# A change to a kernel

A Trainium2 kernel in raw Bass. Each change is traced through the code before it is run; then its result is given, and at the end why.

## The inputs

The reference program's inputs, by name, type and shape:

~~~text
L0_attn_resid: float32 [2, 1024, 128]
L0_attn_norm_w: float32 [128]
L0_attn_skip_w: float32 [256, 128]
L0_attn_in_w: float32 [256, 128]
L0_attn_conv_w: float32 [256, 1, 4]
L0_attn_conv_b: float32 [256]
L0_attn_Wd1: float32 [64, 256]
L0_attn_Wd2_w: float32 [256, 64]
L0_attn_Wd2_b: float32 [256]
L0_attn_WB: float32 [16, 256]
L0_attn_WC: float32 [16, 256]
L0_attn_A_log: float32 [256, 16]
L0_attn_W_D: float32 [256]
L0_attn_out_w: float32 [128, 256]
L0_ffn_Wqkv: float32 [6, 128, 3072]
L0_ffn_q_scale: float32 [6, 64]
L0_ffn_k_scale: float32 [6, 64]
L0_ffn_Wo: float32 [6, 1024, 128]
L0_ffn_ln_g: float32 [6, 128]
L0_ffn_ln_b: float32 [6, 128]
L0_ffn_W1: float32 [6, 128, 682]
L0_ffn_b1: float32 [6, 682]
L0_ffn_W2: float32 [6, 341, 128]
L0_ffn_b2: float32 [6, 128]
L0_c: float32 [2, 128]
L0_wmod: float32 [128, 768]
~~~

## The kernel

This version passes the check below. Parts that the changes do not touch are left out, as marked.

~~~python
from contextlib import ExitStack
import numpy as np
import concourse.bass as bass
from concourse import mybir
F32 = mybir.dt.float32
BF16 = mybir.dt.bfloat16
ALU = mybir.AluOpType
ACT = mybir.ActivationFunctionType
AX = mybir.AxisListType
P = 128
B, L, D = 2, 1024, 128
T = B * L
TILES = T // P
CH = 512
NCH = T // CH
E, N, DDELTA, DCONV = 256, 16, 64, 4
HALVES = E // P
EPS = 1e-5
DEPTH, HEADS, DH, WIN = 6, 16, 64, 32
INNER = HEADS * DH
PAIRS = HEADS // 2
STEP = 256
# ... lines 23 to 29 stand in the diff
FAR = 1e30
LN_SCALE = 2.0 ** 16
NVEC = 9
def wait(eng, sem, value):
    if isinstance(value, int) and value <= 0:
        return
    eng.wait_ge(sem, value)
def load_set(nc, act, k):
    act.add_instruction(mybir.InstLoadActFuncSet(name=nc.get_next_instruction_name(), act_func_set_id=k))
def bcast_last(ap, n):
    return ap.unsqueeze(len(ap.shape)).to_broadcast(list(ap.shape) + [n])
def mamba_block(nc, d, keep):
    with ExitStack() as ctx:
        def sb(name, shape, dt=F32):
            return ctx.enter_context(nc.sbuf_tensor(name, shape, dt))
        def sem(name):
            return ctx.enter_context(nc.semaphore(name))
        XT, XRES, XS, MOD, ident, ones, epsc = (keep[k] for k in ("XT", "XRES", "XS", "MOD", "ident", "ones", "epsc"))
        W, QKS, QK4, TC, TS, MASKB, identb = (keep[k] for k in ("W", "QKS", "QK4", "TC", "TS", "MASKB", "identb"))
        ps = keep["ps"]
# ... lines 50 to 52 left out
        XC = sb("XC", [P, HALVES, T])
# ... lines 54 to 65 left out
        cols = sb("cols", [P, HALVES, 3])
# ... lines 67 to 73 left out
        HC = [scr[:, 8, :], scr[:, 9, :]]
        AEP = ps[:, 0:2, :].rearrange("p a b -> p (a b)")
        B_rows = nc.dram_tensor("B_rows", (N, T), F32).ap()
# ... lines 77 to 82 left out
        MASK = scr[:, 4, 0:4 * P]
# ... lines 84 to 101 left out
        y_d, y_g, o_ps, o_h, x_new = (sem(k) for k in ("y_d", "y_g", "o_ps", "o_h", "x_new"))
# ... lines 103 to 105 left out
        ld_qks, ld_tab, ld_w0, ld_mask, q4, tabs, s_half = (
            sem("t0_" + k) for k in ("ld_qks", "ld_tab", "ld_w", "ld_mask", "q4", "tabs", "s_half"))
# ... lines 108 to 116 left out
        def _(sp):
# ... lines 118 to 121 left out
            for dst, src in ((norm_w[:], d["norm_w"]), (w_in[:], d["in_wT"]), (w_tap[:], d["conv_rows"]),
                             (w_skip[:], d["skip_wT"])):
                sp.dma_start(dst, src).then_inc(ld_in, 16)
            for dst, src in ((cols[:], d["cols"]), (w_cat[:], d["w_cat"]), (w_d2[:], d["Wd2T"]),
                             (a_log[:], d["A_log"]), (w_out[:], d["out_wT"])):
                sp.dma_start(dst, src).then_inc(ld_w, 16)
            sp.dma_start(QKS[:], d["qks"]).then_inc(ld_qks, 16)
            sp.dma_start(MASK, d["mask"]).then_inc(ld_mask, 16)
            def fetch(b, n, k):
                src = B_rows[bass.ds(n, 1), b * L:(b + 1) * L].to_broadcast([P, L])
                sp.dma_start(BQ[k], src).then_inc(b_in[k], 16)
# ... lines 133 to 167 left out
        def _(pe):
            def turn(c):
                pe.wait_ge(ld_x[c], 16)
                wait(pe, s_xt, c - 1)
                for k in range(CH // P):
                    mm = nc.tensor.transpose(ps[:, c % 2, k * P:(k + 1) * P], x_in[:, c * 4 + k, :], ident[:])
                mm.then_inc(s_xtp, 1)
# ... lines 175 to 186 left out
            def conv(c, h, bank):
                pe.wait_ge(xn, c + 1)
                for tap in range(DCONV):
                    mm = nc.tensor.matmul(ps[:, bank, :], w_tap[:, tap, h * P:(h + 1) * P], xn_cols(c, tap),
                                          start=(tap == 0), stop=(tap == DCONV - 1))
                mm.then_inc(conv_ps, 1)
# ... lines 193 to 195 left out
            def cat(c, bank):
                pe.wait_ge(xc, 2 * c + 2)
                for h in range(HALVES):
                    mm = nc.tensor.matmul(ps[0:DDELTA + 2 * N, bank, :], w_cat[:, h, :], chunk(XC[:, h, :], c),
                                          start=(h == 0), stop=(h == HALVES - 1))
                mm.then_inc(cat_ps, 1)
# ... lines 202 to 213 left out
            for j in range(6):
                mm = nc.tensor.matmul(ps[:, 7, j * B:(j + 1) * B], w_mod[:, j * D:(j + 1) * D], cT[:],
                                      start=True, stop=True)
            mm.then_inc(s_mod, 1)
# ... lines 218 to 269 left out
            def spread(b, n):
                wait(pe, hc, (b * N + n) * HALVES)
                row = ident[DDELTA:DDELTA + 2 * N, DDELTA + N + n:DDELTA + N + n + 1].to_broadcast([2 * N, P])
                for k in range(2):
                    mm = nc.tensor.matmul(ps[:, 2 + k, :], row,
                                          MID[DDELTA:DDELTA + 2 * N, b * L + k * CH:b * L + (k + 1) * CH],
                                          start=True, stop=True)
                mm.then_inc(c_ps, 1)
            def state(b, n, h, first=False, last=False):
# ... lines 279 to 281 left out
                for k in range(2):
                    mm = nc.tensor.matmul(ps[:, 4 + 2 * h + k, :], ident[:], HC[h][:, k * CH:(k + 1) * CH],
# ... lines 284 to 301 left out
            def out(c):
                pe.wait_ge(y_g, max(4, 2 * c + 2))
                for h in range(HALVES):
                    mm = nc.tensor.matmul(ps[:, c, :], w_out[:, h, :], chunk(XC[:, h, :], c),
# ... lines 306 to 328 left out
        def _(act):
# ... lines 330 to 343 left out
            def level(c):
                act.wait_ge(r_ps, c + 1)
                nc.scalar.activation(RMS[:, c, :], ps[:, 5, :], ACT.Ln, bias=epsc[:]).then_inc(r_ln, 1)
                act.wait_ge(r_ln, c + 1)
                nc.scalar.activation(RMS[:, c, :], RMS[:, c, :], ACT.Exp, scale=-0.5).then_inc(r_rstd, 1)
            def silu(c, h, bank):
                act.wait_ge(conv_ps, 2 * c + h + 1)
                nc.scalar.activation(chunk(XC[:, h, :], c), ps[:, bank, :], ACT.Silu,
                                     bias=cols[:, h, 0:1]).then_inc(xc, 1)
# ... lines 353 to 355 left out
            def middle(c, bank):
                act.wait_ge(cat_ps, c + 1)
                nc.scalar.copy(chunk(MID, c), ps[0:DDELTA + 2 * N, bank, :]).then_inc(mid, 1)
            def soft(c, banks):
                for h in range(HALVES):
                    n = 2 * c + h
                    act.wait_ge(dl_ps, n + 1)
                    nc.scalar.activation(SOFT[:, n, :], ps[:, banks[h], :], ACT.Abs,
                                         bias=cols[:, h, 1:2]).then_inc(sp_abs, 1)
                act.wait_ge(sp_abs, 2 * c + 2)
                both = SOFT[:, 2 * c:2 * c + 2, :]
                nc.scalar.activation(both, both, ACT.Exp, scale=-1.0).then_inc(sp_exp, 1)
                act.wait_ge(sp_exp, c + 1)
                nc.scalar.activation(both, both, ACT.Ln, bias=1.0).then_inc(sp_ln, 1)
# ... lines 370 to 388 left out
            nc.scalar.activation(a_neg[:], a_log[:], ACT.Exp).then_inc(s_aexp, 1)
# ... lines 390 to 417 left out
            def decay(b, n, h):
                t = (b * N + n) * HALVES + h
                wait(act, scan, t)
                nc.scalar.activation(AEP, DL[:, h, b * L:(b + 1) * L], ACT.Exp,
                                     scale=a_neg[:, h, bass.ds(n, 1)]).then_inc(ae, 1)
# ... lines 423 to 433 left out
            def inverse2(c):
                act.wait_ge(v2_ps, c + 1)
                nc.scalar.activation(RST[:, c, :], ps[:, c, :], ACT.Ln, bias=epsc[:]).then_inc(lnv2, 1)
                act.wait_ge(lnv2, c + 1)
                nc.scalar.activation(RST[:, c, :], RST[:, c, :], ACT.Exp, scale=-0.5).then_inc(rstd2, 1)
            def upper(c):
                act.wait_ge(z2, c + 1)
                nc.scalar.activation(XS[0:D // 2, c // 2, PAD + (c % 2) * CH:PAD + (c % 2 + 1) * CH],
                                     CEN[0:D // 2, c, :], ACT.Identity, bias=MOD[0:D // 2, 3, c // 2:c // 2 + 1],
                                     scale=MOD[0:D // 2, 4, c // 2:c // 2 + 1]).then_inc(xs_ready, 1)
# ... lines 444 to 456 left out
        def _(dve):
# ... lines 458 to 460 left out
            def scaled(c):
                dve.wait_ge(rstd, c + 1)
                dve.wait_ge(sq, c + 1)
                nc.vector.tensor_tensor(CEN[:, c, :], CEN[:, c, :], RST[:, c, :], ALU.mult).then_inc(z, 1)
            def normed(c):
                dve.wait_ge(r_rstd, c + 1)
                dve.wait_ge(hh, c + 1)
                nc.vector.tensor_tensor(xn_cols(c), chunk(H1, c), RMS[:, c, :], ALU.mult).then_inc(xn, 1)
# ... lines 469 to 482 left out
            for i, j in enumerate((2, 5)):
                nc.vector.tensor_scalar(gtmp[:, i, 0, :], MOD[:, j, :], 0.0, 2.0, ALU.is_ge, ALU.mult).then_inc(s_modf, 1)
                nc.vector.scalar_tensor_tensor(gtmp[:, i, 1, :], MOD[:, j, :], -1.0, MOD[:, j, :],
                                               ALU.mult, ALU.max).then_inc(s_modf, 1)
# ... lines 487 to 489 left out
            for i, j in enumerate((2, 5)):
                nc.vector.scalar_tensor_tensor(MOD[:, j, :], gtmp[:, i, 0, :], -1.0, gtmp[:, i, 1, :],
                                               ALU.add, ALU.mult).then_inc(s_modf, 1)
            dve.wait_ge(s_aexp, 1)
            nc.vector.tensor_scalar(a_neg[:], a_neg[:], -1.0, None, ALU.mult).then_inc(s_aneg, 1)
            def relu(c, banks):
                for h in range(HALVES):
                    n = 2 * c + h
                    dve.wait_ge(sp_abs, n + 1)
                    nc.vector.tensor_scalar(chunk(DL[:, h, :], c), ps[:, banks[h], :], cols[:, h, 1:2], 0.0,
# ... lines 500 to 515 left out
            dve.wait_ge(s_half, 1)
            def do_scan(b, n, h):
# ... lines 518 to 521 left out
                nc.vector.tensor_tensor_scan(HS[h], AEP, DU[h], 0.0, ALU.mult, ALU.add).then_inc(scan, 1)
            def do_hc(b, n, h):
# ... lines 524 to 527 left out
                nc.vector.tensor_tensor(HC[h], HS[h], ps[:, 2:4, :].rearrange("p a b -> p (a b)"),
                                        ALU.mult).then_inc(hc, 1)
            for b in range(B):
# ... lines 531 to 542 left out
                for h in range(HALVES):
                    dve.wait_ge(yacc, (b + 1) * N * HALVES - 1 + h)
                    v = XC[:, h, b * L:(b + 1) * L]
                    nc.vector.scalar_tensor_tensor(v, v, cols[:, h, 2:3],
                                                   ps[:, 4 + 2 * h:6 + 2 * h, :].rearrange("p a b -> p (a b)"),
                                                   ALU.mult, ALU.add).then_inc(y_d, 1)
            def residual(c):
                dve.wait_ge(o_ps, c + 1)
                nc.vector.tensor_tensor(chunk(H1, c), chunk(H1, c), ps[:, c, :], ALU.add).then_inc(o_h, 1)
                dve.wait_ge(o_h, c + 1)
                nc.vector.scalar_tensor_tensor(chunk(XRES, c), chunk(H1, c), modcol(2, c // 2), chunk(XT, c),
                                               ALU.mult, ALU.add).then_inc(x_new, 1)
# ... lines 555 to 560 left out
            def scaled2(c):
                dve.wait_ge(rstd2, c + 1)
                dve.wait_ge(sq2, c + 1)
                nc.vector.tensor_tensor(CEN[:, c, :], CEN[:, c, :], RST[:, c, :], ALU.mult).then_inc(z2, 1)
# ... lines 565 to 578 left out
        def _(pool):
            nc.gpsimd.memset(ident[:], 0.0).then_inc(s_id0, 1)
            pool.wait_ge(s_id0, 1)
            nc.gpsimd.affine_select(out=ident[:], in_=ident[:], compare_op=ALU.not_equal, fill=1.0, base=0,
# ... lines 583 to 586 left out
            nc.gpsimd.memset(XS[:, :, 0:PAD + 1], 0.0).then_inc(s_pads, 1)
            pool.wait_ge(ld_in, 64)
            nc.gpsimd.tensor_scalar(w_in[:], w_in[:], norm_w[:, 0:1], None, ALU.mult).then_inc(s_fold, 1)
            nc.gpsimd.tensor_scalar(w_skip[:], w_skip[:], norm_w[:, 0:1], None, ALU.mult).then_inc(s_taps, 1)
            pool.wait_ge(s_fold, 1)
            pool.wait_ge(s_pads, 2)
            nc.gpsimd.tensor_tensor(w_tap[:], w_tap[:], w_in[:].unsqueeze(1).to_broadcast([P, DCONV, E]),
                                    ALU.mult).then_inc(s_taps, 1)
            pool.wait_ge(s_modf, 2)
            for c in range(NCH):
                pool.wait_ge(z, c + 1)
                nc.gpsimd.tensor_scalar(chunk(H1, c), CEN[:, c, :], modcol(1, c // 2), modcol(0, c // 2),
# ... lines 599 to 606 stand in the diff
            def drives(c, h):
                if h == 0:
                    pool.wait_ge(delta, c + 1)
                    pool.wait_ge(r_ps, NCH)
                u = U[:, h, c * CH:(c + 1) * CH]
                nc.gpsimd.tensor_tensor(u, DL[:, h, c * CH:(c + 1) * CH], XC[:, h, c * CH:(c + 1) * CH],
                                        ALU.mult).then_inc(u_done, 1)
            def scale_table(k):
# ... lines 615 to 618 left out
                nc.gpsimd.tensor_tensor(piece, piece, QK4[:].rearrange("p x h d -> p (x h d)"), ALU.mult).then_inc(tabs, 1)
            def drive(b, m, k, h):
# ... lines 621 to 624 left out
                nc.gpsimd.tensor_tensor(DU[h], U[:, h, b * L:(b + 1) * L], BQ[k], ALU.mult).then_inc(du, 1)
            def gate(c, h):
# ... lines 627 to 629 left out
                nc.gpsimd.tensor_tensor(v, v, chunk(SK[:, h, :], c), ALU.mult).then_inc(y_g, 1)
# ... lines 631 to 659 left out
            for c in range(NCH):
                pool.wait_ge(z2, c + 1)
                lo = PAD + 1 + (c % 2) * CH
                nc.gpsimd.tensor_scalar(XS[D // 2:D, c // 2, lo:lo + CH], CEN[D // 2:D, c, :],
                                        MOD[D // 2:D, 4, c // 2:c // 2 + 1], MOD[D // 2:D, 3, c // 2:c // 2 + 1],
                                        ALU.mult, ALU.add).then_inc(xs_ready, 1)
def transformer_block(nc, d, keep):
    with ExitStack() as ctx:
        def sb(name, shape, dt=F32):
            return ctx.enter_context(nc.sbuf_tensor(name, shape, dt))
        def sem(name):
            return ctx.enter_context(nc.semaphore(name))
        XT, XRES, XS, MOD, ident, ones, epsc = (keep[k] for k in ("XT", "XRES", "XS", "MOD", "ident", "ones", "epsc"))
        W, QKS, QK4, MASKB, identb = (keep[k] for k in ("W", "QKS", "QK4", "MASKB", "identb"))
        ps = keep["ps"]
# ... lines 675 to 678 left out
        TC = keep["TC"] + [sb("TC1", [P, L // P, 2 * P])]
        TS = keep["TS"] + [sb("TS1", [P, L // P, 2 * P])]
        lnb = sb("lnb", [P, 1])
        QKT = sb("QKT", [P, 2, PAD + L])
        V = sb("V", [P, 16, 4, DH + 1])
# ... lines 684 to 686 left out
        HID = sb("HID", [P, 2, 3, CH])
        SQ = sb("SQ", [P, 2, 8, DH])
        PC = sb("PC", [P, 2, 8, DH])
        PS = sb("PS", [P, 2, 8, DH])
        QK = sb("QK", [P, 2, 8, DH])
        SS = sb("SS", [P, 2, 16])
        RN = sb("RN", [P, 2, 16])
        MN = sb("MN", [P, 2, 4])
        PR = sb("PR", [P, 2, 2, P])
        PT = sb("PT", [P, 2, 2, P])
        RC = sb("RC", [P, 2, 4])
        ON = sb("ON", [P, 2, 4, DH])
        DG = sb("DG", [P, B, P])
# ... lines 700 to 704 left out
        v_sh = [sem("v_sh%d" % k) for k in range(4)]
        (qk_ps, v_ps, sq, v_cp, ss, ssm, lns, rn, prods, rot, qk, qkT_ps, qkT, s_ps, mn, pr, pT_ps, pT, o_ps,
         rc, on, oT_ps, oT) = (sem("a_" + k) for k in (
             "qk_ps", "v_ps", "sq", "v_cp", "ss", "ssm", "lns", "rn", "prods", "rot", "qk", "qkT_ps", "qkT", "s_ps",
             "mn", "pr", "pT_ps", "pT", "o_ps", "rc", "on", "oT_ps", "oT"))
        (q4, tabs, wo_ps, x1, mean_ps, cen, fsq, var_ps, lnv, rstd, z, xg, gate_ps, gel, up_ps, hid, w2_ps, x2) = (
            sem("f_" + k) for k in (
                "q4", "tabs", "wo_ps", "x1", "mean_ps", "cen", "sq", "var_ps", "lnv", "rstd", "z", "xg", "gate_ps",
                "gel", "up_ps", "hid", "w2_ps", "x2"))
        fT_ps, fcp, s_dg = (sem(k) for k in ("fT_ps", "fcp", "s_dg"))
        stored = [sem("stored%d" % c) for c in range(NCH)]
# ... lines 716 to 724 stand in the diff
            return m // PHASE % B, m // (2 * PHASE), m % PHASE // 4, m % 4, m % 2
        def x_cols(b, c):
            return XS[:, b, PAD + c * CH:PAD + (c + 1) * CH]
        def x_halves(b, c):
            lo = PAD + c * CH
            return (slice(0, D // 2), XS[0:D // 2, b, lo:lo + CH]), (slice(D // 2, D), XS[D // 2:D, b, lo + 1:lo + 1 + CH])
# ... lines 731 to 746 left out
        def _(sp):
            def load_pair(l, i):
                sp.dma_start(W[:, i, :, :], qkv_dram[l, :, i]).then_inc(w_pair[i], 16)
# ... lines 750 to 760 left out
            for part in range(2):
                for m, (lo_, size) in enumerate(MT):
# ... lines 763 to 769 left out
            for n in range(DRAIN):
                u, t = n % PHASE, n // PHASE - 1 if n < NSTEPS else -1
                if n < NSTEPS:
                    b, l, i, s, par = place(n)
                    sp.wait_ge(v_cp, n + 1)
                    if n >= 4:
                        sp.wait_ge(v_sh[n % 4], 32 * (n // 4))
                    k0 = 2 * (n % 8)
                    k1 = k0 + 1 if s == 0 else k0
                    sp.dma_start(V[WIN:P, k0:k0 + 2, 2:4, :], V[0:P - WIN, k0:k0 + 2, 0:2, :]).then_inc(v_sh[n % 4], 16)
                    sp.dma_start(V[0:WIN, k1:k0 + 2, 2:4, :], V[P - WIN:P, k1 - 1:k0 + 1, 0:2, :]).then_inc(v_sh[n % 4], 16)
# ... lines 781 to 788 left out
                if t >= 1 and t % 2 == 1 and t < 2 * DEPTH - 1:
                    l = t // 2 + 1
                    if u == U_WO[1] + 1:
# ... lines 792 to 794 left out
                    if u == U_FFN + 1:
# ... lines 796 to 810 left out
            for k in range(4):
                sp.wait_ge(v_sh[k], 8 * NSTEPS)
# ... lines 813 to 815 left out
            sp.wait_ge(w_2, 32 * DEPTH)
        def window(slot, quad):
            return quad // 2 * 4 + slot * 2 + quad % 2
        spread_tiles = [(0, 0), (1, 2), (0, 1), (1, 3), (0, 2), (1, 0), (0, 3), (1, 1)]
# ... lines 820 to 893 stand in the diff
            def project(n):
                if n >= NSTEPS:
                    return
                b, l, i, s, par = place(n)
                if s == 0 and b == 0:
                    wait(pe, w_pair[i], 16 * l)
                if s % 2 == 0 and i == 0 and l > 0:
                    pe.wait_ge(x2, 2 * (n // PHASE - 2) + s // 2 + 1)
# ... lines 902 to 915 stand in the diff
                if not 0 <= m < NSTEPS:
# ... lines 917 to 928 stand in the diff
                                      stop=(k == PAIRS - 1), skip_group_check=True)
                if k == PAIRS - 1:
                    mm.then_inc(wo_ps, 1)
            def out_proj(t, c):
# ... lines 933 to 935 left out
                pe.wait_ge(oT, PHASE * (t + 1) - 2 + 2 * c)
# ... lines 937 to 964 left out
            def w2_product(t, c):
                for m, (m0, size) in enumerate(MT):
                    mm = nc.tensor.matmul(ps[:, w2_bank(t, c), :], W2[0:size, m, :], HID[0:size, c, m, :],
                                          start=(m == 0), stop=(m == 2))
                mm.then_inc(w2_ps, 1)
            def feed_forward(t, n):
# ... lines 971 to 974 left out
                wait(pe, qkT, min(n - 3, NSTEPS))
# ... lines 976 to 991 left out
            def out_rows(b, c, bank):
                for k in range(4):
                    cols = slice((2 * b + c) * CH + k * P, (2 * b + c) * CH + (k + 1) * P)
                    nc.tensor.matmul(ps[:, bank, k * P:(k + 1) * P], XRES[:, cols], ident[:], start=True, stop=False)
                    mm = nc.tensor.matmul(ps[:, bank, k * P:(k + 1) * P], XT[:, cols], DG[:, b, :], start=False, stop=True)
                mm.then_inc(fT_ps, 1)
            for n in range(DRAIN):
# ... lines 999 to 1009 stand in the diff
                        if u == U_WO[c]:
                            out_proj(t, c)
                        if u == U_MEAN[c]:
                            mean(t, c)
                        if u == U_VAR[c]:
                            var(t, c)
                    if u == U_FFN:
# ... lines 1017 to 1019 left out
                for c, k in early_wo.get(n - NSTEPS, ()):
                    pe.wait_ge(oT, PHASE * LAST + 4 * k + 2 + 2 * c)
# ... lines 1022 to 1029 left out
            pe.wait_ge(oT, NSTEPS)
# ... lines 1031 to 1034 left out
            pe.wait_ge(qkT, NSTEPS)
# ... lines 1036 to 1061 left out
            for c in range(2):
                pe.wait_ge(x2, 2 * LAST + c + 1)
                if c == 0:
                    pe.wait_ge(on, NSTEPS)
                    pe.wait_ge(v_cp, NSTEPS)
                    pe.wait_ge(pT, NSTEPS)
                out_rows(1, c, 5 + c)
        @block.scalar
        def _(act):
# ... lines 1071 to 1078 stand in the diff
                act.wait_ge(lns, p + 1)
# ... lines 1080 to 1108 stand in the diff
                    return
                b, l, i, s, par = place(m)
                act.wait_ge(qkT_ps, m + 1)
                wait(act, s_ps, m - 2)
                c0 = PAD + s * STEP
                nc.scalar.copy(QKT[:, :, c0:c0 + STEP], ps[:, 2, :].rearrange("p (x c) -> p x c", x=2)).then_inc(qkT, 1)
            def squares(n):
                if n >= NSTEPS:
                    return
                act.wait_ge(qk_ps, n + 1)
                wait(act, ss, n - 1)
                nc.scalar.activation(SQ[:, n % 2, :, :].rearrange("p a d -> p (a d)"), ps[:, n % 2, :],
                                     ACT.Square).then_inc(sq, 1)
            def copy_p(n):
                m = n - 6
                if not 0 <= m < NSTEPS:
# ... lines 1125 to 1131 stand in the diff
                act.wait_ge(v_ps, n + 1)
                if n < 6:
                    act.wait_ge(s_ones, 2)
# ... lines 1135 to 1141 stand in the diff
            def inverse(t, c):
                k0 = 2 * t + c
                act.wait_ge(var_ps, k0 + 1)
                nc.scalar.activation(DEV[:, c, :], ps[:, var_bank(t, c), :], ACT.Ln, bias=epsc[:]).then_inc(lnv, 1)
                act.wait_ge(lnv, k0 + 1)
                nc.scalar.activation(DEV[:, c, :], DEV[:, c, :], ACT.Exp, scale=-0.5).then_inc(rstd, 1)
            def gates(t, ks):
                if t == 0:
                    act.wait_ge(ld_vec, 16 * 7)
                for k in ks:
                    c, m = k // 3, k % 3
                    m0, size = MT[m]
                    act.wait_ge(gate_ps, 6 * t + k + 1)
                    wait(act, w2_ps, 2 * t)
                    nc.scalar.activation(HID[0:size, c, m, :], ps[0:size, gate_bank(t, k), :], ACT.Gelu,
# ... lines 1157 to 1182 stand in the diff
                            deviation(t, c)
                        if u == U_INV[c]:
                            inverse(t, c)
            def copy_rows(c):
                act.wait_ge(fT_ps, c + 1)
                nc.scalar.copy(OUT[:, 4 * c:4 * c + 4, :].rearrange("p k m -> p (k m)"), ps[:, 3 + c, :]).then_inc(fcp, 1)
# ... lines 1189 to 1194 left out
            load_set(nc, act, GELU)
            gates(LAST, range(6))
            copy_rows(2)
            copy_rows(3)
# ... lines 1199 to 1225 stand in the diff
                p, k = n // 2, n % 2
                dve.wait_ge(sq, n + 1)
                wait(dve, rn, p - 1)
                nc.vector.tensor_reduce(SS[:, p % 2, 8 * k:8 * k + 8], SQ[:, n % 2, :, :], AX.X, ALU.add).then_inc(ss, 1)
            def clamp_pair(n):
                p = n // 2 - 1
                if n % 2 or not 0 <= p < NSTEPS // 2:
                    return
                dve.wait_ge(ss, 2 * p + 2)
                nc.vector.tensor_scalar(SS[:, p % 2, :], SS[:, p % 2, :], 1e-24, None, ALU.max).then_inc(ssm, 1)
            def tables(n):
                m = n - 1
                if not 0 <= m < NSTEPS:
                    return
                b, l, i, s, par = place(m)
                if i == 0 and b == 0:
                    wait(dve, tabs, 8 * (l - 1) + 2 * s + 2)
                dve.wait_ge(sq, m + 1)
                wait(dve, rot, m - 1)
                src = ps[:, par, :].rearrange("p (k c) -> p k c", k=2)
                nc.vector.tensor_tensor(PC[:, par, :, :].rearrange("p (k a) d -> p k (a d)", k=2), src,
                                        TC[l % 2][:, 2 * s:2 * s + 2, :], ALU.mult)
                nc.vector.tensor_tensor(PS[:, par, :, :].rearrange("p (k a) d -> p k (a d)", k=2), src,
                                        TS[l % 2][:, 2 * s:2 * s + 2, :], ALU.mult).then_inc(prods, 1)
# ... lines 1250 to 1259 left out
            def hidden(t):
                for k in range(6):
# ... lines 1262 to 1265 left out
                    nc.vector.scalar_tensor_tensor(HID[0:size, c, m, :], ps[0:size, up_bank(t, k), :], vec(3 + m, t // 2, size),
                                                   HID[0:size, c, m, :], ALU.add, ALU.mult).then_inc(hid, 1)
# ... lines 1268 to 1277 left out
            def last_norm(c):
                k0 = 2 * LAST + c
                dve.wait_ge(rstd, k0 + 1)
                nc.vector.tensor_tensor(CEN[:, c, :], CEN[:, c, :], DEV[:, c, :], ALU.mult).then_inc(z, 1)
                dve.wait_ge(z, k0 + 1)
                nc.vector.tensor_scalar(CEN[:, c, :], CEN[:, c, :], vec(0, LAST // 2), vec(1, LAST // 2),
# ... lines 1284 to 1293 stand in the diff
                        if u == U_WO[c]:
                            add_attn(t, c)
                        if u == U_MEAN[c]:
                            centre(t, c)
                    if u == U_FFN:
# ... lines 1299 to 1308 left out
        def _(pool):
            nc.gpsimd.memset(VEC[:], 0.0).then_inc(s_vz, 1)
            nc.gpsimd.memset(V[:, :, :, DH:DH + 1], 1.0).then_inc(s_ones, 1)
            nc.gpsimd.memset(QKT[:, :, 0:PAD], 0.0).then_inc(s_ones, 1)
            pool.wait_ge(s_ones, 2)
            nc.gpsimd.memset(V[0:WIN, 0:16:8, 2:4, :], 0.0).then_inc(s_v0, 1)
            nc.gpsimd.memset(lnb[:], float(np.log(LN_SCALE) / 2)).then_inc(s_lnb, 1)
            for b in range(B):
                nc.gpsimd.tensor_scalar(DG[:, b, :], ident[:], MOD[:, 5, b:b + 1], None, ALU.mult).then_inc(s_dg, 1)
# ... lines 1318 to 1321 left out
            def scale_table(l, j):
# ... lines 1323 to 1326 left out
                nc.gpsimd.tensor_tensor(piece, piece, QK4[:].rearrange("p x h d -> p (x h d)").unsqueeze(1)
                                        .to_broadcast([P, 2, 2 * P]), ALU.mult).then_inc(tabs, 1)
            def rotate(n):
# ... lines 1330 to 1334 left out
                par, hd = m % 2, DH // 2
                nc.gpsimd.tensor_tensor(QK[:, par, :, 0:hd], PC[:, par, :, 0:hd], PS[:, par, :, hd:DH], ALU.add)
                nc.gpsimd.tensor_tensor(QK[:, par, :, hd:DH], PC[:, par, :, hd:DH], PS[:, par, :, 0:hd],
# ... lines 1338 to 1340 left out
                nc.gpsimd.tensor_tensor(QK[:, par, :, :], QK[:, par, :, :], bcast_last(RN[:, m // 2 % 2, 8 * par:8 * par + 8], DH),
                                        ALU.mult).then_inc(qk, 1)
            def scaled(t, c):
# ... lines 1344 to 1349 left out
                nc.gpsimd.tensor_tensor(CEN[:, c, :], CEN[:, c, :], DEV[:, c, :], ALU.mult).then_inc(z, 1)
            def affine(t, c):
                k0 = 2 * t + c
                pool.wait_ge(z, k0 + 1)
                nc.gpsimd.tensor_scalar(CEN[:, c, :], CEN[:, c, :], vec(0, t // 2), vec(1, t // 2),
                                        ALU.mult, ALU.add).then_inc(xg, 1)
            for n in range(DRAIN):
                u, t = n % PHASE, n // PHASE - 1 if n < NSTEPS else -1
                b, l, i, s, par = place(n)
                rotate(n)
                if b == 1 and l + 1 < DEPTH and u >= U_TAB:
                    if u == U_TAB:
                        scale_rows(l + 1)
                    elif (u - U_TAB) % 2 == 0:
                        scale_table(l + 1, (u - U_TAB) // 2 - 1)
                if b == 0 and 0 < l < DEPTH and u == 1:
                    scale_table(l, 7)
                if t >= 0:
                    for c in range(2):
                        if u == U_Z[c]:
                            scaled(t, c)
                        if u == U_Z[c] + 1:
                            affine(t, c)
def adaln_kernel(nc, d):
    with ExitStack() as ctx:
        def sb(name, shape, dt=F32):
            return ctx.enter_context(nc.sbuf_tensor(name, shape, dt))
        keep = {
            "XT": sb("XT", [P, T]),
            "XRES": sb("XRES", [P, T]),
            "XS": sb("XS", [P, B, PAD + L + 1]),
            "MOD": sb("MOD", [P, 6, B]),
            "ident": sb("ident", [P, P]),
            "ones": sb("ones", [P, P]),
            "epsc": sb("epsc", [P, 1]),
            "W": sb("W", [P, PAIRS, 3, P]),
            "QKS": sb("QKS", [P, DEPTH, 2, DH]),
# ... lines 1387 to 1393 stand in the diff
        mamba_block(nc, d, keep)
        transformer_block(nc, d, keep)
def rotary_tables():
    half = np.arange(0, DH, 2, dtype=np.float32)
    inv_freq = (np.float32(1.0) / np.float32(10000.0) ** (half / np.float32(DH))).astype(np.float32)
    t = np.arange(L, dtype=np.float32)
    freqs = t[:, None] * inv_freq[None, :]
    base = ((half + np.float32(0.4 * DH)) / np.float32(1.4 * DH)).astype(np.float32)
    power = (t - L // 2) / (WIN // 2)
    scale = (base[None, :].astype(np.float64) ** power[:, None].astype(np.float64)).astype(np.float32)
    cos, sin = np.cos(freqs), np.sin(freqs)
    c2, s2 = np.concatenate([cos, cos], -1), np.concatenate([sin, -sin], -1)
    sc2 = np.concatenate([scale, scale], -1)
    out = []
    for tab in (c2, s2):
        qk = np.stack([tab * sc2 * np.float32(-np.sqrt(DH)), tab * (np.float32(1.0) / sc2)], 1)
        qk = np.repeat(qk[:, :, None, :], 2, axis=2).reshape(L // P, P, 4 * DH)
        out.append(np.ascontiguousarray(qk.transpose(1, 0, 2)).astype(np.float32))
    return out
def score_mask():
    q = np.arange(P)[:, None] % WIN
    c = np.arange(2 * WIN)[None, :]
    ok = (c >= q) & (c <= q + WIN)
    m = np.where(ok, 0.0, FAR).astype(np.float32)
    m = np.broadcast_to(m[:, None, None, None, :], (P, 2, 2, 2, 2 * WIN)).copy()
    m[0:WIN, 1, :, 0, 0:WIN] = FAR
    return m.reshape(P, -1)
def kernel(**inputs):
# ... lines 1422 to 1436 left out
    d = {
# ... lines 1438 to 1443 left out
        "cols": give("cols", np.concatenate([halves(m["conv_b"]), halves(m["Wd2_b"]), halves(m["W_D"])], 2)),
# ... lines 1445 to 1455 left out
        "qks": give("qks", np.broadcast_to(np.stack([f["q_scale"], f["k_scale"]], 1)[None], (P, DEPTH, 2, DH))),
# ... lines 1457 to 1464 left out
~~~

## The check

Each version is built for the chip and then run in the instruction-level simulator with its race detector on. The run must end, and the outputs must be finite and agree with the reference within bounds. A version can fail by a data race, a semaphore race, a deadlock, NaN or inf, wrong values, a read of memory that it has not written, or a refusal by the build. The simulator fills memory that was never written with NaN and refuses most reads of bytes that still belong to an earlier tile. The race detector takes semaphore waits and drains, with what follows from them, as order. Queue order serves between TensorE's matmuls and transposes, except in the row-tile case below; on another engine it does not order a compute instruction's write after an earlier compute instruction's read, whatever the distance. It also counts as data races, when nothing orders them, two engines on one PSUM bank and 32-partition quadrant, reads included; two matmuls from different row tiles of one tiling mode into one bank and quadrant; and two Pool instructions in which different Q7 cores both read or both write the same 16 partitions, the cores being counted from each operand's start partition. A wait on an engine's compute instruction covers its earlier compute instructions. Most reads of SBUF or PSUM bytes last written under another tensor's name are refused, padding included.

## Change 1, to the kernel above

~~~diff
--- before.py
+++ after.py
@@ -23,7 +23,7 @@
 PHASE = PAIRS * L // STEP
 NSTEPS = PHASE * B * 6
 EXP_LN, GELU, SILU = 6, 10, 18
-U_WO, U_MEAN, U_DEV, U_VAR, U_INV, U_Z, U_FFN, U_TAB = (6, 8), (7, 9), (8, 10), (10, 12), (11, 13), (12, 14), 16, 17
+U_WO, U_MEAN, U_DEV, U_VAR, U_INV, U_Z, U_FFN, U_TAB = (7, 9), (8, 10), (9, 11), (11, 13), (12, 14), (13, 15), 17, 17
 DI = int(D * 4 * 2 / 3)
 MT = [(0, 128), (128, 128), (256, DI - 256)]
 PAD = WIN
@@ -599,8 +599,9 @@
                                         ALU.mult, ALU.add).then_inc(hh, 1)
             pool.wait_ge(ld_mask, 16)
             pool.wait_ge(s_id, 1)
-            nc.gpsimd.tensor_copy(MASKB[:].rearrange("p f h c -> p (f h c)"), MASK).then_inc(s_half, 1)
-            nc.gpsimd.tensor_copy(identb[:], ident[:])
+            for f, first in enumerate((1, 0, 0)):
+                nc.gpsimd.tensor_copy(MASKB[:, f, :, :].rearrange("p h c -> p (h c)"), MASK[:, first * 2 * P:(first + 1) * 2 * P])
+            nc.gpsimd.tensor_copy(identb[:], ident[:]).then_inc(s_half, 1)
             pool.wait_ge(ld_qks, 16)
             for h in range(2):
                 nc.gpsimd.tensor_copy(QK4[:, :, h, :], QKS[:, 0, :, :]).then_inc(q4, 1)
@@ -716,9 +717,9 @@
         s_vz, s_ones, s_v0, s_lnb = (
             sem(k) for k in ("s_vz", "s_ones", "s_v0", "s_lnb"))
         LAST = 2 * DEPTH - 1
-        DRAIN = NSTEPS + 8
-        early_wo = {1: [(0, 0), (0, 1)], 2: [(0, 2)], 3: [(0, 3)], 4: [(0, 4), (0, 5)], 5: [(0, 6)],
-                    6: [(0, 7), (1, 0), (1, 1)]}
+        DRAIN = NSTEPS + 9
+        early_wo = {2: [(0, 0), (0, 1)], 3: [(0, 2)], 4: [(0, 3)], 5: [(0, 4), (0, 5)], 6: [(0, 6)],
+                    7: [(0, 7), (1, 0), (1, 1)]}
         qkv_dram = d["Wqkv"].rearrange("l p (t i m) -> l p i t m", t=3, i=PAIRS)
         wo_dram = d["Wo"].rearrange("l (i p) m -> l p i m", p=P)
         def place(m):
@@ -820,74 +821,81 @@
         @block.tensor
         def _(pe):
             def steady(n):
-                return 8 <= n < NSTEPS
+                return 10 <= n < NSTEPS
             def out_transposed(n):
-                m = n - 8
+                m = n - 9
                 if not 0 <= m < NSTEPS:
                     return
                 if not steady(n):
-                    wait(pe, pr, min(n - 5, NSTEPS))
+                    wait(pe, pr, min(n - 6, NSTEPS))
+                    wait(pe, mn, min(n - 6 + n % 2, NSTEPS))
                     wait(pe, oT, m)
                 pe.wait_ge(on, m + 1)
                 for k in range(2):
+                    if steady(n) and n % 2 == 1 and k == 1:
+                        pe.wait_ge(v_cp, n)
                     src = ON[:, m % 2, :, :].rearrange("p (k h) d -> p k (h d)", k=2)[:, k, :]
-                    mm = nc.tensor.transpose(ps[:, 3, (1 + k) * P:(2 + k) * P], src, ident[:])
+                    mm = nc.tensor.transpose(ps[:, 3, (2 + k) * P:(3 + k) * P], src, ident[:])
                 mm.then_inc(oT_ps, 1)
             def scores(n):
-                m = n - 5
-                if not 0 <= m < NSTEPS:
-                    return
-                b, l, i, s, par = place(m)
-                if m == 0:
+                if n % 2 or not 0 <= n - 6 < NSTEPS:
+                    return
+                if n == 6:
                     pe.wait_ge(s_ones, 2)
                 if not steady(n):
-                    wait(pe, pr, m)
-                    wait(pe, oT, m - 3)
-                    pe.wait_ge(qkT, m + 1)
+                    wait(pe, pr, n - 6)
+                    wait(pe, oT, min(n - 9, NSTEPS))
+                    pe.wait_ge(qkT, n - 4)
+                f = int(place(n - 6)[3] != 0)
                 for h in range(2):
+                    if h == 0:
+                        pe.wait_ge(v_cp, min(n, NSTEPS))
                     if steady(n) and h == 1:
-                        pe.wait_ge(v_sh[(n - 7) % 4], 32 * ((n - 7) // 4 + 1))
-                    nc.tensor.matmul(ps[:, 3 + h, 0:P], identb[:], MASKB[:, int(s == 0), h, :], start=True, stop=True)
+                        pe.wait_ge(v_sh[(n - 8) % 4], 32 * ((n - 8) // 4 + 1))
+                    nc.tensor.matmul(ps[:, 3 + h, 0:2 * P].rearrange("p (f c) -> p f c", f=2), identb[:],
+                                     MASKB[:, f:f + 2, h, :], start=True, stop=True)
                 if steady(n):
-                    pe.wait_ge(pT, n - 6)
-                for slot in range(2):
-                    for h, quad in spread_tiles:
-                        c0 = PAD + s * STEP + window(slot, quad) * WIN
-                        mm = nc.tensor.matmul(ps[32 * quad:32 * quad + 32, 3 + h, slot * DH:(slot + 1) * DH],
-                                              QKT[DH * h:DH * h + DH, 0, c0:c0 + WIN],
-                                              QKT[DH * h:DH * h + DH, 1, c0 - WIN:c0 + WIN],
-                                              start=False, stop=True, skip_group_check=True)
-                mm.then_inc(s_ps, 1)
+                    pe.wait_ge(v_sh[(n - 7) % 4], 32 * ((n - 7) // 4 + 1))
+                for m in (n - 6, n - 5):
+                    s = place(m)[3]
+                    for slot in range(2):
+                        for h, quad in spread_tiles:
+                            c0 = PAD + s * STEP + window(slot, quad) * WIN
+                            o0 = (m % 2) * P + slot * DH
+                            mm = nc.tensor.matmul(ps[32 * quad:32 * quad + 32, 3 + h, o0:o0 + DH],
+                                                  QKT[DH * h:DH * h + DH, 0, c0:c0 + WIN],
+                                                  QKT[DH * h:DH * h + DH, 1, c0 - WIN:c0 + WIN],
+                                                  start=False, stop=True, skip_group_check=True)
+                    mm.then_inc(s_ps, 1)
             def values(n):
-                m = n - 7
-                if not 0 <= m < NSTEPS:
+                if n % 2 or not 0 <= n - 8 < NSTEPS:
                     return
                 if not steady(n):
-                    pe.wait_ge(pT, m + 1)
-                    pe.wait_ge(v_sh[m % 4], 32 * (m // 4 + 1))
-                    wait(pe, on, m)
-                wait(pe, v_cp, min(n, NSTEPS))
-                for h in range(2):
-                    for slot, quad in spread_tiles:
-                        j = window(slot, quad)
-                        r = slice(64 * slot, 64 * slot + 64)
-                        mm = nc.tensor.matmul(ps[32 * quad:32 * quad + 32, 5 + slot, h * (DH + 1):(h + 1) * (DH + 1)],
-                                              PT[r, m % 2, h, 32 * quad:32 * quad + 32],
-                                              V[r, 2 * (m % 8) + j // 4, 2 * (1 - j % 2) + h, :], start=True, stop=True)
-                mm.then_inc(o_ps, 1)
+                    for m in (n - 8, n - 7):
+                        pe.wait_ge(v_sh[m % 4], 32 * (m // 4 + 1))
+                    wait(pe, on, n - 8)
+                pe.wait_ge(pT, n - 6)
+                for m in (n - 8, n - 7):
+                    for h in range(2):
+                        for slot, quad in spread_tiles:
+                            j = window(slot, quad)
+                            r = slice(64 * slot, 64 * slot + 64)
+                            o0 = (2 * (m % 2) + h) * (DH + 1)
+                            mm = nc.tensor.matmul(ps[32 * quad:32 * quad + 32, 5 + slot, o0:o0 + DH + 1],
+                                                  PT[r, m % 2, h, 32 * quad:32 * quad + 32],
+                                                  V[r, 2 * (m % 8) + j // 4, 2 * (1 - j % 2) + h, :], start=True, stop=True)
+                    mm.then_inc(o_ps, 1)
             def qk_transposed(n):
                 m = n - 4
                 if not 0 <= m < NSTEPS:
                     return
-                if not steady(n):
+                if not steady(n) or n % 2:
                     wait(pe, qkT, m)
                 pe.wait_ge(qk, m + 1)
                 for x in range(2):
                     for k in range(2):
-                        if steady(n) and (x, k) == (0, 1):
-                            pe.wait_ge(pr, n - 5)
-                        if steady(n) and (x, k) == (1, 0):
-                            wait(pe, oT, n - 8)
+                        if steady(n) and n % 2 == 0 and (x, k) == (1, 0):
+                            pe.wait_ge(oT, n - 9)
                         src = QK[:, m % 2, :, :].rearrange("p (k x h) d -> p k x (h d)", k=2, x=2)[:, k, x, :]
                         mm = nc.tensor.transpose(ps[:, 2, (x * 2 + k) * P:(x * 2 + k + 1) * P], src, ident[:])
                 mm.then_inc(qkT_ps, 1)
@@ -902,14 +910,23 @@
                 wait(pe, prods, n - 1)
                 cols = [XS[:, b, PAD + s * STEP + k * P:PAD + s * STEP + (k + 1) * P] for k in range(2)]
                 for k in range(2):
+                    if k == 1 and n % 2 == 0:
+                        wait(pe, mn, n - 4)
                     mm = nc.tensor.matmul(ps[:, par, k * 2 * P:(k + 1) * 2 * P], cols[k],
                                           W[:, i, 0:2, :].rearrange("p t m -> p (t m)"), start=True, stop=True)
                 mm.then_inc(qk_ps, 1)
+            def project_v(n):
+                if n >= NSTEPS:
+                    return
+                b, l, i, s, par = place(n)
+                cols = [XS[:, b, PAD + s * STEP + k * P:PAD + s * STEP + (k + 1) * P] for k in range(2)]
                 if not steady(n):
                     wait(pe, v_cp, n)
-                wait(pe, on, n - 6)
+                wait(pe, pr, n - 5)
                 for k in range(2):
-                    mm = nc.tensor.matmul(ps[:, 5, (2 + k) * P:(3 + k) * P], cols[k], W[:, i, 2, :], start=True, stop=True)
+                    if steady(n) and n % 2 == 1 and k == 1:
+                        pe.wait_ge(pT, n - 6)
+                    mm = nc.tensor.matmul(ps[:, 4, (2 + k) * P:(3 + k) * P], cols[k], W[:, i, 2, :], start=True, stop=True)
                 mm.then_inc(v_ps, 1)
             def p_transposed(n):
                 m = n - 6
@@ -917,12 +934,14 @@
                     return
                 if not steady(n):
                     wait(pe, pT, m)
-                    wait(pe, on, m)
                     pe.wait_ge(pr, m + 1)
+                wait(pe, on, min(n - 6 - n % 2, NSTEPS))
                 for h in range(2):
-                    if h == 1 and 7 <= n < NSTEPS - 1:
+                    if h == 1 and n % 2 and 7 <= n < NSTEPS - 1:
                         pe.wait_ge(qkT, n - 3)
-                    mm = nc.tensor.transpose(ps[:, 6, (2 + h) * P:(3 + h) * P], PR[:, m % 2, h, :], ident[:])
+                    if h == 1 and n % 2 == 0 and steady(n + 1):
+                        pe.wait_ge(oT, n - 8)
+                    mm = nc.tensor.transpose(ps[:, 5 + h, 3 * P:4 * P], PR[:, m % 2, h, :], ident[:])
                 mm.then_inc(pT_ps, 1)
             def out_pair(t, c, k):
                 mm = nc.tensor.matmul(ps[:, wo_bank(t, c), :], WO[:, k, :], OT[:, c, k, :], start=(k == 0),
@@ -999,11 +1018,15 @@
                 u, t = n % PHASE, n // PHASE - 1 if n < NSTEPS else -1
                 if u == U_FFN + 1 and t >= 0:
                     pe.wait_ge(x2, 2 * t + 1)
-                qk_transposed(n)
+                if n % 2 == 0:
+                    qk_transposed(n)
                 out_transposed(n)
                 scores(n)
                 values(n)
                 project(n)
+                if n % 2 == 0:
+                    qk_transposed(n + 1)
+                project_v(n)
                 p_transposed(n)
                 if t >= 0:
                     for c in range(2):
@@ -1071,8 +1094,8 @@
             load_set(nc, act, EXP_LN)
             act.wait_ge(s_lnb, 1)
             def norm_pair(n):
-                p = (n - 3) // 2
-                if n % 2 == 0 or not 0 <= p < NSTEPS // 2:
+                p = (n - 2) // 2
+                if n % 2 or not 0 <= p < NSTEPS // 2:
                     return
                 act.wait_ge(ssm, p + 1)
                 nc.scalar.activation(SS[:, p % 2, :], SS[:, p % 2, :], ACT.Ln, scale=LN_SCALE).then_inc(lns, 1)
@@ -1080,29 +1103,31 @@
                 wait(act, qk, 2 * p - 2)
                 nc.scalar.activation(RN[:, p % 2, :], SS[:, p % 2, :], ACT.Exp, scale=-0.5, bias=lnb[:]).then_inc(rn, 1)
             def exponents(n):
-                m = n - 5
+                m = n - 6
                 if not 0 <= m < NSTEPS:
                     return
                 act.wait_ge(mn, m + 1)
                 wait(act, pT_ps, m - 1)
+                if m % 2:
+                    wait(act, oT_ps, min(n - 8, NSTEPS))
                 for h in range(2):
                     for slot in range(2):
+                        o0 = (m % 2) * P + slot * DH
                         e = nc.scalar.activation(PR[:, m % 2, h, slot * DH:(slot + 1) * DH],
-                                                 ps[:, 3 + h, slot * DH:(slot + 1) * DH], ACT.Exp, scale=-1.0,
-                                                 bias=MN[:, m % 2, 2 * h + slot:2 * h + slot + 1])
+                                                 ps[:, 3 + h, o0:o0 + DH], ACT.Exp, scale=-1.0,
+                                                 bias=MN[:, h, 2 * (m % 2) + slot:2 * (m % 2) + slot + 1])
                 e.then_inc(pr, 1)
             def copy_out(n):
-                m = n - 8
+                m = n - 9
                 if not 0 <= m < NSTEPS:
                     return
                 b, l, i, s, par = place(m)
                 act.wait_ge(oT_ps, m + 1)
-                act.wait_ge(s_ps, min(n - 4, NSTEPS))
-                act.wait_ge(mn, min(n - 4, NSTEPS))
+                act.wait_ge(mn, min(n - 4 - n % 2, NSTEPS))
                 if i == 0 and m >= PHASE:
                     act.wait_ge(wo_ps, 2 * (m // PHASE - 1) + s // 2 + 1)
                 nc.scalar.copy(OT[:, s // 2, i, (s % 2) * STEP:(s % 2 + 1) * STEP].rearrange("p (w k c) -> p k w c", w=2, k=2),
-                               ps[:, 3, P:3 * P].rearrange("p (k w c) -> p k w c", k=2, w=2)).then_inc(oT, 1)
+                               ps[:, 3, 2 * P:4 * P].rearrange("p (k w c) -> p k w c", k=2, w=2)).then_inc(oT, 1)
             def copy_qk(n):
                 m = n - 4
                 if not 0 <= m < NSTEPS:
@@ -1125,7 +1150,7 @@
                     return
                 act.wait_ge(pT_ps, m + 1)
                 wait(act, o_ps, m - 1)
-                nc.scalar.copy(PT[:, m % 2, :, :].rearrange("p h q -> p (h q)"), ps[:, 6, 2 * P:4 * P]).then_inc(pT, 1)
+                nc.scalar.copy(PT[:, m % 2, :, :], ps[:, 5:7, 3 * P:4 * P]).then_inc(pT, 1)
             def copy_v(n):
                 if n >= NSTEPS:
                     return
@@ -1135,7 +1160,7 @@
                 wait(act, o_ps, n - 7)
                 k0 = 2 * (n % 8)
                 nc.scalar.copy(V[:, k0:k0 + 2, 0:2, 0:DH],
-                               ps[:, 5, 2 * P:4 * P].rearrange("p (k a d) -> p k a d", k=2, d=DH)).then_inc(v_cp, 1)
+                               ps[:, 4, 2 * P:4 * P].rearrange("p (k a d) -> p k a d", k=2, d=DH)).then_inc(v_cp, 1)
             def deviation(t, c):
                 act.wait_ge(cen, 2 * t + c + 1)
                 nc.scalar.activation(DEV[:, c, :], CEN[:, c, :], ACT.Square).then_inc(fsq, 1)
@@ -1157,26 +1182,34 @@
                                          bias=vec(6 + m, t // 2, size)).then_inc(gel, 1)
             for n in range(DRAIN):
                 u, t = n % PHASE, n // PHASE - 1 if n < NSTEPS else -1
-                norm_pair(n)
-                copy_qk(n)
-                exponents(n)
+                if n % 2 == 0:
+                    copy_qk(n)
+                    norm_pair(n)
+                    exponents(n)
+                    copy_out(n)
+                    squares(n)
+                    copy_v(n)
+                else:
+                    exponents(n)
+                    copy_p(n - 1)
+                    copy_qk(n)
                 if u == U_FFN and t >= 0:
                     load_set(nc, act, GELU)
                     gates(t, (0,))
+                    copy_v(n)
+                    gates(t, (1,))
                     copy_p(n)
-                    gates(t, (1,))
-                    copy_v(n)
                     gates(t, (2,))
                     copy_out(n)
                     gates(t, (3,))
                     squares(n)
                     gates(t, (4, 5))
                     load_set(nc, act, EXP_LN)
-                else:
+                elif n % 2:
                     copy_out(n)
                     squares(n)
+                    copy_v(n)
                     copy_p(n)
-                    copy_v(n)
                 if t >= 0:
                     for c in range(2):
                         if u == U_DEV[c]:
@@ -1199,27 +1232,26 @@
         @block.vector
         def _(dve):
             def least(n):
-                m = n - 5
-                if not 0 <= m < NSTEPS:
-                    return
-                dve.wait_ge(s_ps, m + 1)
-                wait(dve, pr, m - 1)
-                nc.vector.tensor_reduce(MN[:, m % 2, :].rearrange("p (h a) -> p h a", h=2),
-                                        ps[:, 3:5, 0:P].rearrange("p h (a d) -> p h a d", d=DH),
-                                        AX.X, ALU.min).then_inc(mn, 1)
+                if n % 2 or not 0 <= n - 6 < NSTEPS:
+                    return
+                dve.wait_ge(s_ps, n - 4)
+                wait(dve, pr, n - 6)
+                nc.vector.tensor_reduce(MN[:], ps[:, 3:5, 0:2 * P].rearrange("p h (a d) -> p h a d", d=DH),
+                                        AX.X, ALU.min).then_inc(mn, 2)
             def normalise(n):
-                m = n - 7
-                if not 0 <= m < NSTEPS:
-                    return
-                dve.wait_ge(o_ps, m + 1)
-                o = ps[:, 5:7, 0:2 * (DH + 1)].rearrange("p s (h d) -> p s h d", h=2)
-                inv = RC[:, m % 2, :].rearrange("p (s h) -> p s h", s=2)
-                wait(dve, on, m - 1)
-                nc.vector.reciprocal(inv.unsqueeze(3), o[:, :, :, DH:DH + 1]).then_inc(rc, 1)
-                dve.wait_ge(rc, m + 1)
-                wait(dve, oT_ps, m - 1)
-                nc.vector.tensor_tensor(ON[:, m % 2, :, :].rearrange("p (s h) d -> p s h d", s=2), o[:, :, :, 0:DH],
-                                        bcast_last(inv, DH), ALU.mult).then_inc(on, 1)
+                p = (n - 8) // 2
+                if n % 2 or not 0 <= n - 8 < NSTEPS:
+                    return
+                dve.wait_ge(o_ps, 2 * p + 2)
+                o = ps[:, 5:7, 0:4 * (DH + 1)].rearrange("p s (q d) -> p s q d", q=4)
+                wait(dve, on, 2 * p)
+                nc.vector.reciprocal(RC[:].unsqueeze(3), o[:, :, :, DH:DH + 1]).then_inc(rc, 1)
+                dve.wait_ge(rc, p + 1)
+                for k in range(2):
+                    wait(dve, oT_ps, 2 * p + k - 1)
+                    nc.vector.tensor_tensor(ON[:, k, :, :].rearrange("p (s h) d -> p s h d", s=2),
+                                            o[:, :, 2 * k:2 * k + 2, 0:DH], bcast_last(RC[:, :, 2 * k:2 * k + 2], DH),
+                                            ALU.mult).then_inc(on, 1)
             def norms(n):
                 if n >= NSTEPS:
                     return
@@ -1284,10 +1316,10 @@
                                         ALU.mult, ALU.add).then_inc(xg, 1)
             for n in range(DRAIN):
                 u, t = n % PHASE, n // PHASE - 1 if n < NSTEPS else -1
+                clamp_pair(n)
+                tables(n)
                 least(n)
                 normalise(n)
-                clamp_pair(n)
-                tables(n)
                 norms(n)
                 if t >= 0:
                     for c in range(2):
@@ -1387,7 +1419,7 @@
             "QK4": sb("QK4", [P, 2, 2, DH]),
             "TC": [sb("TC0", [P, L // P, 2 * P])],
             "TS": [sb("TS0", [P, L // P, 2 * P])],
-            "MASKB": sb("MASKB", [P, 2, 2, P], BF16),
+            "MASKB": sb("MASKB", [P, 3, 2, P], BF16),
             "identb": sb("identb", [P, P], BF16),
             "ps": ctx.enter_context(nc.psum_tensor("ps", [P, 8, CH], F32)),
         }
~~~

### Trace

1. Hunks in order.
- Constants: the `U_*` steps move by one, `U_FFN` 16 to 17; `U_TAB` stays 17.
- Pool: `MASKB` becomes three blocks; `s_half` moves onto the `identb` copy.
- `DRAIN` = NSTEPS + 9; `early_wo` keys shift by one.
- PE: `steady` starts at 10. `out_transposed` runs at m = n-9 into bank 3 cols 256:512. `scores` and `values` run on even n for two steps each. `project_v` is split off into bank 4 cols 256:512. `p_transposed` goes to banks 5 and 6, cols 384:512. Waits on `pr`, `mn`, `oT`, `v_cp`, `v_sh`, `pT` move. `qk_transposed(n + 1)` is issued on even n.
- ACT: `norm_pair` on even n, `exponents` at n-6, `copy_out` at n-9, new sources for `copy_p` and `copy_v`, new order.
- DVE: `least` and `normalise` work on pairs, `mn` rises by 2; new order.
- `MASKB` allocation is [P, 3, 2, P].

2. Constants. PHASE = 32, NSTEPS = 384, DRAIN = 393. `out_proj(t, 0)` at u = 7 wants oT >= 32(t+1)-2; `copy_out` at u = 6 handles m = 32(t+1)-3 and gives exactly that. For c = 1, u = 9 wants 32(t+1), given at u = 8. The last `copy_out`, m = 383, runs at n = 392, the last trip. In `early_wo`, key 7 (n = 391) with (0, 7) wants oT >= 352+30 = 382, given at n = 390. Consistent.

3. Masks. `(1, 0, 0)` gives block 0 = the s==0 mask and blocks 1, 2 = the ordinary one. `f` is 0 for s = 0, so the pair reads blocks 0, 1; for s = 2 it reads 1, 2. The output is 256 contiguous fp32 in one bank. `s_half` now fires on the `identb` copy, and a wait on it covers the earlier copies. Closed.

4. Shapes. `MN[:]` is [P,2,4], index (h, 2*(m%2)+slot), matching `o0 = (m % 2) * P + slot * DH`. `values` writes o0 = (2*(m%2)+h)*65, up to col 260, below 384. `normalise` takes q = 2k..2k+1 for ON[k], the same index. RC is guarded by `wait(dve, on, 2 * p)`. Closed.

5. Banks 3 and 4. Can ACT `exponents` meet PE? At even n, `project_v(n)` waits `pr, n - 5`, which is exponents(n). exponents(n+1), with m odd, waits oT_ps >= n-7, which is out_transposed(n+1), after project_v(n) on PE. project_v(n+1) waits pr >= n-4. scores(n) waits `v_cp` >= n, so copy_v(n-1) has left bank 4. out_transposed at even n follows `pe.wait_ge(oT, n - 9)` in qk_transposed(n); at odd n it follows the `oT, n - 8` wait of p_transposed(n-1). copy_out(n) waits mn >= n-4-n%2, so scores and `least` are past. In the drain, n = 390 waits pr >= 384, given by exponents(389). Closed.

6. Banks 5 and 6. p_transposed(n) waits on >= n-6-n%2, so the last `normalise` is over. values(n) waits pT >= n-6, so both `copy_p` reads are over; the odd p_transposed has pT >= n-6 from `project_v`, k == 1. values(n+2) over old outputs follows the `on` wait of p_transposed(n). Closed.

7. Deadlock? At even n, PE project(n) wants mn >= n-4, i.e. least(n). That needs s_ps from scores(n), earlier on PE, and tables(n), which needs squares(n-1). project_v(n) wants exponents(n), which needs only least(n) and an older pT_ps. At odd n, project_v(n) wants pT >= n-6, from copy_p(n-1), placed after exponents(n), which needs out_transposed(n), first on PE at n. No cycle appears in the printed lines.

8. FFN at u = 17, odd. ACT calls copy_p(n-1), then the interleaved branch, so each copy occurs once. qk_transposed(n+1) at even 16 fills bank 2 for n = 17, and the printed wait in `feed_forward` wants qkT >= n-3. The bank functions of the FFN are left out, so nothing is claimed about them.

9. The V ring. SP at step j, after `sp.wait_ge(v_cp, n + 1)`, copies within slot j and, when s != 0 (k1 = k0), reads `V[P - WIN:P, k1 - 1:k0 + 1, 0:2, :]`. Row k0-1 belongs to slot j-1. `copy_v(n)` overwrites slot n%8, which is slot n-8, the row that shift DMA j = n-7 reads. Who orders DMA n-7 before copy_v(n)? The old `scores(n)`, at every steady n, waited `v_sh[(n - 7) % 4]` for DMA n-7, ahead of the projection whose `v_ps` copy_v needs. The new `scores` runs only on even n and waits for DMAs n-8 and n-7. Even n is covered.

10. Odd n: the latest waits are those of scores(n-1), for DMAs n-9 and n-8. DMA n-7 is not among them. Numbers for n = 13: scores(12) waits v_sh[0] >= 64 (DMA 4) and v_sh[1] >= 64 (DMA 5). DMA 6 has s = 2, k0 = k1 = 12, so its source is V[96:128, 11:13, 0:2, :]. copy_v(13) has k0 = 2*5 = 10 and writes V[:, 10:12, 0:2, 0:DH]. Both touch row k = 11 on partitions 96 to 127.

11. Does another wait order them? copy_v(13) waits v_ps >= 14 and `o_ps, n - 7` = 6. o_ps >= 6 comes from values(12), for m = 4 and 5; it needs V slots 4 and 5 only, plus pT. project_v(13) waits pr >= 8 and pT >= 7; out_transposed(13) waits on >= 5 and v_cp >= 13. None of these depends on v_sh[2] reaching 64. SP itself waits for DMA 6 at step 10 (`v_sh[n % 4], 32 * (n // 4)` = 64), but SP's progress reaches PE or ACT in time only through later shift completions. DMA 10 is awaited much later, and `w_pair` waits are zero at l = 0.

12. The first instance is earlier. copy_v(9) writes rows 2:4; DMA 2 (s = 2, k0 = 4) reads rows 3:5. values(8) waits v_sh[0] and v_sh[1] >= 32 only, and scores(8) is not steady. DMA 2 (v_sh[2] >= 32) is first awaited by PE at scores(10), as v_sh[(10 - 8) % 4], too late for copy_v(9). In the old code `steady(9)` was true and waited for it.

13. Could DMA order on the SP queue help? The Trainium skill, on DMA, says completion is not FIFO per issuing engine and only the full semaphore increment shows that a transfer is over. A wait on DMA 1 or DMA 5 therefore says nothing of DMA 2 or 6. The fault recurs at every n%4 == 1 from 9 on; for n%4 == 3, DMA n-7 has s = 0 and reads only its own slot.

14. Weighing: PSUM handovers, pair indices and queue order close. The `v_sh` wait for DMA n-7 is lost on odd steps, leaving a write-after-read between ACT `copy_v` and the SP shift DMA on V. It rests on missing order, so it does not depend on timing, and is met at n = 9. The forecast is a data race on V.

Verdict before the run: it fails with a data race (chance of passing: 7 in 100).

### Result

The version failed with a data race.

~~~text
RaceCondition: Single-core race (core 0)
WRITE(V) without proper synchronization with prior op READ(V) that updates v_sh2 to 32, but this WRITE only waited on v_sh2 >= 0. The prior op is SDMA packets on HWDGE queue of SP (qSPDynamicHW) engines 0,1,2,3,4,5,6,7,8,9,10,11,12,13,14,15 (#74 on engine 0).
Prior Instruction I-1512 :  SP DMACopy out=[dt.float32@V_set+1170:[[4160, 32], [260, 2], [1, 130]]] in=[dt.float32@V_set+400140:[[4160, 32], [260, 2], [1, 130]]] queue=qSPDynamicHW mode=Copy oob_is_err=True cce_op=AluOpType.bypass single_packet=False ant_dge_precooked=False  update:S[v_sh2]+=16
Current Instruction I-25669 : ACT TensorCopy wait:S[a_o_ps]>=2 out=[dt.float32@V_set+520:[[4160, 128], [260, 2], [65, 2], [1, 64]]] in=[dt.float32@ps_set+2304:[[4096, 128], [1, 256]]]  update:S[a_v_cp]++1
~~~

## Trying a fix

Step 12 found this. The read at V_set+400140 is 96*4160 + 3*260, DMA 2; the write at V_set+520 is copy_v(9), row 2 onward, with no v_sh2 wait. Ordering DMA n-7 in `project(n)` at odd n from 9 restores the lost order through `v_ps`.

~~~diff
--- before.py
+++ after.py
@@ -913,4 +913,6 @@
                     if k == 1 and n % 2 == 0:
                         wait(pe, mn, n - 4)
+                    elif k == 1 and n >= 9:
+                        pe.wait_ge(v_sh[(n - 7) % 4], 32 * ((n - 7) // 4 + 1))
                     mm = nc.tensor.matmul(ps[:, par, k * 2 * P:(k + 1) * 2 * P], cols[k],
                                           W[:, i, 0:2, :].rearrange("p t m -> p (t m)"), start=True, stop=True)
~~~

Even steps keep their waits in values(8) and steady scores; odd steps 9 to 383 now wait before the matmul behind `v_ps`. SP counts each v_sh semaphore to 32 * (n // 4) before its next pair, so the count is safe. The old scores awaited the same transfer at the same step, so a deadlock is unlikely. The main risk is a second fault in the left-out FFN bank functions or another handover that the early race hid. Chance of passing: 70 in 100.

The patched version passed the check.

The pass confirms that the race on V is gone and that the check finds no second fault behind it; the patched version was not run on a chip. The patch cures the fault by making the write wait for the transfer. It orders somewhat more than the race needs: the second half of the `qk_ps` products waits too, and at n % 4 == 3 DMA n-7 reads only its own slot. A place ahead of the matmuls in `project_v` would spare `qk_ps`; that version was not run.

## Why change 1 failed

The rule, which is the message's, is that a write must be ordered after an earlier transfer's read. The Trainium skill on DMA adds that only the full semaphore count shows a transfer over. Before the change `scores` ran at every n and supplied that wait ahead of the projection. On a chip a late DMA would shift overwritten values; how often was not measured.

The trace in hindsight. The forecast was right. Steps 9 and 12 decided it: step 12 names the reported pair exactly. Step 10's n = 13 instance recounts correctly and step 13's n%4 == 1 pattern follows from s = 2, but neither was reported by the run.

Step 7 is false in "which needs only least(n) and an older pT_ps". At even n ACT issues `copy_qk(n)` and `norm_pair(n)` before `exponents(n)`, and its queue is strict FIFO. They need `qk_transposed(n)` and `clamp_pair(n)`, both issued before the instructions that would wait, so no cycle follows.

The patched version's pass settles the PSUM and deadlock doubts of steps 5 to 8 for the checker. Step 8 left the feed-forward banks open because their functions are left out.

To carry over. When a step that ran every iteration is made to run every second one, list each semaphore wait inside it and check who else relied on it at the skipped iterations, above all a ring buffer's writer against a DMA that reads the neighbouring slot.
